# A change to a kernel

A Trainium2 kernel in Tile for eight cores. Each change is traced through the code before it is run; then its result is given, and at the end why.

## The inputs

From the reference program:

~~~python
kernel_name = 'mk_flamingo_gated_d1_seqx_r8_89dc6f'
~~~

The reference program's inputs, by name, type and shape, before any split over the cores:

~~~text
x: bfloat16 [8, 100, 256]
ctx_2048: bfloat16 [8, 1444, 256]
g_xattn: bfloat16 [1]
g_ffn: bfloat16 [1]
L0_xattn_Wq: bfloat16 [256, 2048]
L0_xattn_Wk: bfloat16 [256, 2048]
L0_xattn_Wv: bfloat16 [256, 2048]
L0_xattn_Wo: bfloat16 [2048, 256]
L0_ffn_gate_w: bfloat16 [64, 256]
L0_ffn_w_gate: bfloat16 [64, 176, 256]
L0_ffn_w_up: bfloat16 [64, 176, 256]
L0_ffn_w_down: bfloat16 [64, 256, 176]
L0_ffn_sh_gate: bfloat16 [352, 256]
L0_ffn_sh_up: bfloat16 [352, 256]
L0_ffn_sh_down: bfloat16 [256, 352]
~~~

## The kernel

This version passes the check below.

~~~python
import concourse.bass as bass
import concourse.tile as tile
from concourse import mybir
from concourse.masks import make_identity
F32 = mybir.dt.float32
BF16 = mybir.dt.bfloat16
ACT = mybir.ActivationFunctionType
ALU = mybir.AluOpType
AX = mybir.AxisListType
CORES = ("core_a", "core_b", "hbm")
S, D, NK, H, HD = 100, 256, 1444, 16, 128
E, F, EL, FS = 64, 176, 8, 352
CAP = 150
KT = 12
KLAST = NK - 11 * 128
GH = 4
GN = GH * S
FT = EL * F // 128
LO, HI = 1e-18, 1e18
SPLIT = ((0, 64), (64, 36))
def input_shard_spec():
    return {
        "x": (CORES, None, None),
        "ctx_2048": (CORES, None, None),
        "L0_ffn_w_gate": (CORES, None, None),
        "L0_ffn_w_up": (CORES, None, None),
        "L0_ffn_w_down": (CORES, None, None),
    }
def kernel(tc, ins, outs):
    nc = tc.nc
    out = outs[0]
    with (
        tc.sbuf_pool(name="big", bufs=1) as big,
        tc.sbuf_pool(name="work", bufs=2) as work,
        tc.psum_pool(name="ps_s", bufs=4) as ps_s,
        tc.psum_pool(name="ps_o", bufs=1) as ps_o,
        tc.psum_pool(name="ps_m", bufs=2) as ps_m,
    ):
        x_sb = big.tile([S, D], BF16, name="x_sb")
        ctx = big.tile([128, KT, D], BF16, name="ctx")
        ctx_d = ins["ctx_2048"][0]
        wq = [big.tile([128, 2, 512], BF16, name=f"wq{g}") for g in range(4)]
        wk = [big.tile([128, 2, 512], BF16, name=f"wk{g}") for g in range(4)]
        wv = big.tile([128, 2, H * HD], BF16, name="wv")
        wo = big.tile([128, H, D], BF16, name="wo")
        wq_d = ins["L0_xattn_Wq"][:, :].rearrange("(k p) n -> p k n", p=128)
        wk_d = ins["L0_xattn_Wk"][:, :].rearrange("(k p) n -> p k n", p=128)
        wv_d = ins["L0_xattn_Wv"][:, :].rearrange("(k p) n -> p k n", p=128)
        wo_d = ins["L0_xattn_Wo"][:, :].rearrange("(h p) n -> p h n", p=128)
        def cols(g):
            return slice(g * 512, (g + 1) * 512)
        def ctx_load(eng, a, b):
            eng.dma_start(ctx[:, a:b, :], ctx_d[a * 128 : b * 128, :].rearrange("(k p) d -> p k d", p=128))
        ones = big.tile([128, 512], BF16, name="ones")
        nc.vector.memset(ones[:], 1.0)
        nc.vector.memset(ctx[32:64, 11, :], 0.0)
        nc.vector.memset(ctx[64:128, 11, :], 0.0)
        nc.sync.dma_start(x_sb[:], ins["x"][0])
        nc.scalar.dma_start(wk[0][:], wk_d[:, :, cols(0)])
        nc.sync.dma_start(wq[0][:], wq_d[:, :, cols(0)])
        ctx_load(nc.scalar, 0, 4)
        ctx_load(nc.sync, 4, 8)
        ctx_load(nc.sync, 8, 11)
        nc.sync.dma_start(ctx[0:KLAST, 11, :], ctx_d[11 * 128 : NK, :])
        for g in range(1, 4):
            nc.sync.dma_start(wk[g][:], wk_d[:, :, cols(g)])
            nc.sync.dma_start(wq[g][:], wq_d[:, :, cols(g)])
            if g == 1:
                gsc = big.tile([128, 2], BF16, name="gsc")
                nc.sync.dma_start(gsc[:, 0:1], ins["g_xattn"][:].unsqueeze(0).to_broadcast([128, 1]))
                nc.sync.dma_start(gsc[:, 1:2], ins["g_ffn"][:].unsqueeze(0).to_broadcast([128, 1]))
                nc.sync.dma_start(wv[:, :, 0:1024], wv_d[:, :, 0:1024])
                nc.sync.dma_start(wo[:, 0:8, :], wo_d[:, 0:8, :])
        nc.sync.dma_start(wv[:, :, 1024:2048], wv_d[:, :, 1024:2048])
        nc.sync.dma_start(wo[:, 8:16, :], wo_d[:, 8:16, :])
        gw = big.tile([E, D], BF16, name="gw")
        nc.sync.dma_start(gw[:], ins["L0_ffn_gate_w"][:, :])
        wg = big.tile([128, FT, D], BF16, name="wg")
        wu = big.tile([128, FT, D], BF16, name="wu")
        wd = big.tile([128, 2, EL * F], BF16, name="wd")
        nc.sync.dma_start(
            wg[:], ins["L0_ffn_w_gate"][:, :, :].rearrange("e f d -> (e f) d").rearrange("(p t) d -> p t d", t=FT)
        )
        nc.sync.dma_start(
            wu[:], ins["L0_ffn_w_up"][:, :, :].rearrange("e f d -> (e f) d").rearrange("(p t) d -> p t d", t=FT)
        )
        for m in range(2):
            nc.sync.dma_start(
                wd[:, m, :].rearrange("p (e f) -> p e f", e=EL),
                ins["L0_ffn_w_down"][:, m * 128 : (m + 1) * 128, :].rearrange("e p f -> p e f"),
            )
        shg = big.tile([128, 3, D], BF16, name="shg")
        shu = big.tile([128, 3, D], BF16, name="shu")
        shd = big.tile([128, 2, FS], BF16, name="shd")
        for t, nm in ((shg, "L0_ffn_sh_gate"), (shu, "L0_ffn_sh_up")):
            nc.sync.dma_start(t[:, 0:2, :], ins[nm][0:256, :].rearrange("(k p) d -> p k d", p=128))
            nc.sync.dma_start(t[0:96, 2, :], ins[nm][256:352, :])
        nc.sync.dma_start(shd[:], ins["L0_ffn_sh_down"][:, :].rearrange("(k p) f -> p k f", p=128))
        mhalf = big.tile([S, 1], F32, name="mhalf")
        nc.gpsimd.memset(mhalf[:], -0.5)
        idf = big.tile([128, 128], F32, name="idf")
        make_identity(nc, idf[:])
        idb = big.tile([128, 128], BF16, name="idb")
        nc.vector.tensor_copy(idb[:], idf[:])
        onef = big.tile([128, 1], F32, name="onef")
        nc.vector.memset(onef[:], 1.0)
        pre = big.tile([1, 1], F32, name="pre")
        nc.scalar.activation(pre[:], onef[0:1, :], ACT.Exp)
        ctxT = big.tile([128, 2, KT * 128], BF16, name="ctxT")
        qkT = big.tile([128, 2, H * S], BF16, name="qkT")
        wgT = big.tile([128, 2, EL * F], BF16, name="wgT")
        wuT = big.tile([128, 2, EL * F], BF16, name="wuT")
        wdT = big.tile([128, FT, D], BF16, name="wdT")
        shgT = big.tile([128, 2, FS], BF16, name="shgT")
        shuT = big.tile([128, 2, FS], BF16, name="shuT")
        shdT = big.tile([128, 3, D], BF16, name="shdT")
        gwT = big.tile([128, 2, E], F32, name="gwT")
        xT_all = [big.tile([128, 8, 2 * n], BF16, name=f"xT_all{i}") for i, (_, n) in enumerate(SPLIT)]
        w_all = big.tile([EL, 8, 2 * S], BF16, name="w_all")
        y_all = [big.tile([128, 8, 2 * n], BF16, name=f"y_all{i}") for i, (_, n) in enumerate(SPLIT)]
        fin_all = big.tile([S, 8, D], BF16, name="fin_all")
        xT_own = [big.tile([128, 2 * n], BF16, name=f"xT_own{i}") for i, (_, n) in enumerate(SPLIT)]
        wT_own = big.tile([E, 2 * S], BF16, name="wT_own")
        y_own = [big.tile([128, 8, 2 * n], BF16, name=f"y_own{i}") for i, (_, n) in enumerate(SPLIT)]
        fin_own = big.tile([S, D], BF16, name="fin_own")
        x1 = big.tile([S, D], F32, name="x1")
        lall = big.tile([S, H], F32, name="lall")
        rall = big.tile([S, H], F32, name="rall")
        wba = [big.tile([128, 8 * n], BF16, name=f"wba{i}") for i, (_, n) in enumerate(SPLIT)]
        wkT = [big.tile([128, GH, D], BF16, name=f"wkT{i}") for i in range(2)]
        pbuf = [big.tile([128, KT, GN], BF16, name=f"pbuf{i}") for i in range(2)]
        def layernorm(src, dst, meanwhile=None):
            st = work.tile([S, 6], F32, name="bnst")
            mv = work.tile([S, 2], F32, name="bnmv")
            rs = work.tile([S, 1], F32, name="bnrs")
            nc.vector.bn_stats(st[:], src)
            nc.vector.bn_aggr(mv[:], st[:])
            nc.vector.tensor_scalar(rs[:], mv[:, 1:2], 1e-5, None, ALU.add)
            nc.gpsimd.tensor_tensor(rs[:], rs[:], mhalf[:], ALU.pow)
            if meanwhile:
                meanwhile()
            nc.vector.tensor_scalar(dst, src, mv[:, 0:1], rs[:], ALU.subtract, ALU.mult)
        def mtile(shape, dt, name):
            return ps_m.tile(shape, dt, name=name, tag="m")
        def stile(shape, dt, name):
            return ps_s.tile(shape, dt, name=name, tag="s")
        cc_cm = tc.collective(
            replica_groups=[list(range(8))],
            shared_outs=[xT_all[0][:], xT_all[1][:], w_all[:], y_all[0][:], y_all[1][:], fin_all[:]],
            sems=7,
        )
        cpv, cps = nc.vector.tensor_copy, nc.scalar.copy
        ORDER = {mybir.EngineType.PE, mybir.EngineType.Activation, mybir.EngineType.DVE}
        with cc_cm as cc:
            xn = big.tile([S, D], BF16, name="xn")
            layernorm(x_sb[:], xn[:])
            for p in pbuf:
                nc.gpsimd.memset(p[32:64, 11, :], 0.0)
                nc.gpsimd.memset(p[64:128, 11, :], 0.0)
            emat = big.tile([EL, 128], BF16, name="emat")
            nc.gpsimd.memset(emat[:], 1.0)
            nc.gpsimd.affine_select(
                out=emat[:], in_=emat[:], pattern=[[1, 128]], compare_op=ALU.is_ge, fill=0.0, base=0,
                channel_multiplier=-16,
            )
            nc.gpsimd.affine_select(
                out=emat[:], in_=emat[:], pattern=[[-1, 128]], compare_op=ALU.is_ge, fill=0.0, base=15,
                channel_multiplier=16,
            )
            one8 = big.tile([EL, 8], F32, name="one8")
            nc.vector.memset(one8[:], 1.0)
            tri = big.tile([S, S], BF16, name="tri")
            nc.gpsimd.memset(tri[:], 1.0)
            nc.gpsimd.affine_select(
                out=tri[:], in_=tri[:], pattern=[[1, S]], compare_op=ALU.is_ge, fill=0.0, base=0,
                channel_multiplier=-1,
            )
            tg = big.tile([128, 2], F32, name="tg")
            xnT = big.tile([128, 2, S], BF16, name="xnT")
            qT = [None] * 4
            def warm(n):
                for _ in range(n):
                    pt = stile([128, 512], F32, "pwarm")
                    nc.tensor.matmul(pt[:], ones[:, 0:128], ones[:], start=True, stop=True)
            def fill(n):
                pt = ps_o.tile([128, 512], F32, name="pfill", tag="ot0")
                for _ in range(n):
                    nc.tensor.matmul(pt[:], ones[:, 0:128], ones[:], start=True, stop=True)
            def xn_tr():
                pt = mtile([128, 2, 128], BF16, "ptx")
                for k in range(2):
                    nc.tensor.transpose(pt[:, k, 0:S], xn[:, k * 128 : (k + 1) * 128], idb[0:S, 0:S])
                cpv(xnT[:], pt[:, :, 0:S])
            def prep_w(g, cp=cpv):
                pw = mtile([128, 8, 128], BF16, "pw")
                for j in range(GH):
                    for k in range(2):
                        nc.tensor.transpose(pw[:, j * 2 + k, :], wk[g][:, k, j * HD : (j + 1) * HD], idb[:])
                cp(wkT[g % 2][:], pw[:].rearrange("p (j k) d -> p j (k d)", k=2))
            def prep_q(g):
                qT[g] = work.tile([128, GN], BF16, name="qT")
                step = 2 if g == 0 else GH
                for j0 in range(0, GH, step):
                    pq = mtile([128, GN], F32, "pq")
                    for j in range(j0, j0 + step):
                        for k in range(2):
                            nc.tensor.matmul(
                                pq[:, j * S : (j + 1) * S], wq[g][:, k, j * HD : (j + 1) * HD], xnT[:, k, :],
                                start=(k == 0), stop=(k == 1),
                            )
                    c = slice(j0 * S, (j0 + step) * S)
                    (cps if j0 else cpv)(qT[g][:, c], pq[:, c])
            def prep_k(g, k, cp=cpv):
                pk = mtile([128, GN], F32, "pk")
                for j in range(GH):
                    nc.tensor.matmul(
                        pk[:, j * S : (j + 1) * S], wkT[g % 2][:, j, k * 128 : (k + 1) * 128],
                        qT[g][:, j * S : (j + 1) * S], start=True, stop=True,
                    )
                cp(qkT[:, k, g * GN : (g + 1) * GN], pk[:])
            def ctx_tr(c, cp):
                pt = stile([128, 8, 128], BF16, "ptc")
                for j in range(4):
                    kt = c * 4 + j
                    for k in range(2):
                        nc.tensor.transpose(pt[:, k * 4 + j, :], ctx[:, kt, k * 128 : (k + 1) * 128], idb[:])
                cp(ctxT[:, :, c * 512 : (c + 1) * 512], pt[:].rearrange("p (k j) c -> p k (j c)", k=2))
            def score(g, kt):
                sc = stile([128, 512], F32, "sc")
                r = 128 if kt < 11 else KLAST
                for k in range(2):
                    nc.tensor.matmul(
                        sc[:, 0:GN], ctxT[:, k, kt * 128 : (kt + 1) * 128],
                        qkT[:, k, g * GN : (g + 1) * GN], start=(k == 0), stop=(k == 1),
                    )
                nc.scalar.activation(pbuf[g % 2][0:r, kt, :], sc[0:r, 0:GN], ACT.Exp, scale=HD**-0.5)
            ots = {}
            def pv(g, kt):
                if kt == 0:
                    ots[g] = [ps_o.tile([128, 512], F32, name=f"ot{m}") for m in range(2)]
                for m in range(2):
                    nc.tensor.matmul(
                        ots[g][m][:, 0:GN], ctx[:, kt, m * 128 : (m + 1) * 128], pbuf[g % 2][:, kt, :],
                        start=(kt == 0), stop=(kt == KT - 1),
                    )
            s6s, dgs, rls, oTs, uTs = {}, {}, {}, {}, {}
            def den_sum(g):
                p = pbuf[g % 2]
                s6 = work.tile([128, 6, GN], BF16, name="s6", bufs=1)
                nc.vector.tensor_add(s6[:], p[:, 0:6, :], p[:, 6:12, :])
                nc.vector.tensor_add(s6[:, 0:3, :], s6[:, 0:3, :], s6[:, 3:6, :])
                nc.vector.tensor_add(s6[:, 3, :], s6[:, 0, :], s6[:, 1, :])
                nc.vector.tensor_add(s6[:, 4, :], s6[:, 2, :], s6[:, 3, :])
                s6s[g] = s6
            def den_a(g):
                s6 = s6s[g]
                hs = slice(g * GH, (g + 1) * GH)
                pl = mtile([S, GH], F32, "pl")
                for j in range(GH):
                    nc.tensor.matmul(
                        pl[:, j : j + 1], s6[:, 4, j * S : (j + 1) * S], ones[:, 0:1], start=True, stop=True
                    )
                cpv(lall[:, hs], pl[:])
                nc.vector.reciprocal(rall[:, hs], lall[:, hs])
                dg = work.tile([S, GH, S], BF16, name="dg")
                nc.vector.tensor_mul(
                    dg[:], idb[0:S, 0:S].unsqueeze(1).to_broadcast([S, GH, S]),
                    rall[:, hs].unsqueeze(2).to_broadcast([S, GH, S]),
                )
                dgs[g] = dg
            def den_b(g):
                dg = dgs[g]
                pr = mtile([128, GN], F32, "pr")
                nc.tensor.matmul(
                    pr[:], ones[0:S, 0:128], dg[:].rearrange("p j q -> p (j q)"), start=True, stop=True
                )
                rls[g] = work.tile([128, GN], F32, name="rl")
                cps(rls[g][:], pr[:])
            def evict_o(g):
                oTs[g] = [work.tile([128, GN], BF16, name=f"oT{m}") for m in range(2)]
                step = 2 if g == 3 else GH
                for j0 in range(0, GH, step):
                    c = slice(j0 * S, (j0 + step) * S)
                    cpv(oTs[g][0][:, c], ots[g][0][:, c])
                    cps(oTs[g][1][:, c], ots[g][1][:, c])
            def u_mm(g):
                uTs[g] = work.tile([128, GN], BF16, name="uT")
                step = 2 if g == 3 else GH
                for j0 in range(0, GH, step):
                    pu = mtile([128, GN], F32, "pu")
                    for j in range(j0, j0 + step):
                        h = g * GH + j
                        for m in range(2):
                            nc.tensor.matmul(
                                pu[:, j * S : (j + 1) * S], wv[:, m, h * HD : (h + 1) * HD],
                                oTs[g][m][:, j * S : (j + 1) * S], start=(m == 0), stop=(m == 1),
                            )
                    c = slice(j0 * S, (j0 + step) * S)
                    nc.vector.tensor_mul(uTs[g][:, c], pu[:, c], rls[g][:, c])
            def px_mm(g):
                px = mtile([S, D], F32, "px")
                for j in range(GH):
                    nc.tensor.matmul(
                        px[:], uTs[g][:, j * S : (j + 1) * S], wo[:, g * GH + j, :],
                        start=(j == 0), stop=(j == GH - 1),
                    )
                nc.vector.scalar_tensor_tensor(
                    x1[:], px[:], tg[0:S, 0:1], x_sb[:] if g == 0 else x1[:], ALU.mult, ALU.add
                )
            def tr_gu(src, dst, t0, cp):
                n = min(4, FT - t0)
                pt = stile([128, 2, 4, 128], BF16, "ptw")
                for j in range(n):
                    for k in range(2):
                        nc.tensor.transpose(pt[:, k, j, :], src[:, t0 + j, k * 128 : (k + 1) * 128], idb[:])
                cp(
                    dst[:, :, t0 * 128 : (t0 + n) * 128],
                    pt[:].rearrange("p k j c -> p k (j c)")[:, :, 0 : n * 128],
                )
            def tr_d(t0, cp):
                n = min(4, FT - t0)
                pt = stile([128, 4, 2, 128], BF16, "ptd")
                for j in range(n):
                    for k in range(2):
                        nc.tensor.transpose(
                            pt[:, j, k, :], wd[:, k, :].rearrange("p (c t) -> p c t", t=FT)[:, :, t0 + j], idb[:]
                        )
                cp(wdT[:, t0 : t0 + n, :], pt[:, 0:n, :, :].rearrange("p j k d -> p j (k d)"))
            def tr_sh(src, dst, cp):
                pt = stile([128, 2, 512], BF16, "pts")
                for j in range(3):
                    r = 128 if j < 2 else 96
                    for k in range(2):
                        nc.tensor.transpose(
                            pt[:, k, j * 128 : j * 128 + r], src[0:r, j, k * 128 : (k + 1) * 128], idb[0:r, 0:r]
                        )
                cp(dst[:], pt[:, :, 0:FS])
            def tr_shd(cp):
                pt = stile([128, 3, 256], BF16, "pts2")
                for j in range(3):
                    r = 128 if j < 2 else 96
                    for k in range(2):
                        nc.tensor.transpose(
                            pt[0:r, j, k * 128 : (k + 1) * 128], shd[:, k, j * 128 : j * 128 + r], idb[:]
                        )
                cp(shdT[:, 0:2, :], pt[:, 0:2, :])
                cp(shdT[0:96, 2, :], pt[0:96, 2, :])
            def tr_gw(cp):
                pg = mtile([128, 2, E], BF16, "pg")
                for k in range(2):
                    nc.tensor.transpose(pg[:, k, :], gw[:, k * 128 : (k + 1) * 128], idb[0:E, 0:E])
                cp(gwT[:], pg[:])
            with tc.manual_schedule(engines=ORDER):
                warm(6)
                prep_w(0, cps)
                xn_tr()
                prep_q(0)
                ctx_tr(0, cps)
                prep_k(0, 0)
                prep_k(0, 1, cps)
                ctx_tr(1, cpv)
                for kt in range(4):
                    score(0, kt)
                prep_w(1)
                score(0, 4)
                score(0, 5)
                ctx_tr(2, cpv)
                score(0, 6)
                score(0, 7)
                prep_q(1)
                score(0, 8)
                score(0, 9)
                prep_k(1, 0)
                score(0, 10)
                score(0, 11)
                prep_k(1, 1)
                nc.scalar.activation(tg[:], gsc[:], ACT.Tanh)
                for g in range(4):
                    for i in range(6):
                        if g < 3:
                            score(g + 1, 2 * i)
                            score(g + 1, 2 * i + 1)
                        if i == 0 and g == 3:
                            tr_gw(cps)
                            tr_gu(wg, wgT, 0, cps)
                        if i == 0 and g > 0:
                            u_mm(g - 1)
                        pv(g, 2 * i)
                        pv(g, 2 * i + 1)
                        if i == 0:
                            if g < 2:
                                prep_w(g + 2)
                            den_sum(g)
                        if i == 1 and g > 0:
                            px_mm(g - 1)
                        if i == 2 and g < 2:
                            prep_q(g + 2)
                        if i == 3 and g < 2:
                            prep_k(g + 2, 0)
                        if i == 3:
                            den_a(g)
                        if i == 4:
                            if g < 2:
                                prep_k(g + 2, 1)
                            den_b(g)
                        if g == 3 and i == 5:
                            ok = work.tile([S, H], F32, name="ok")
                            cnt = work.tile([S, 1], F32, name="cnt")
                            nc.vector.tensor_scalar(ok[:], lall[:], LO, None, ALU.is_ge)
                            nc.vector.scalar_tensor_tensor(
                                ok[:], lall[:], HI, ok[:], ALU.is_le, ALU.mult, accum_out=cnt[:]
                            )
                            pc = mtile([1, 1], F32, "pc")
                            nc.tensor.matmul(pc[:], cnt[:], onef[0:S, :], start=True, stop=True)
                            flag = work.tile([1, 1], mybir.dt.int32, name="flag")
                            nc.vector.tensor_scalar(flag[:], pc[:], -1.0, float(S * H), ALU.mult, ALU.add)
                    evict_o(g)
                tr_gu(wg, wgT, 4, cps)
                u_mm(3)
                tr_gu(wg, wgT, 8, cpv)
                px_mm(3)
                tr_gu(wu, wuT, 0, cps)
                tr_gu(wu, wuT, 8, cps)
                tr_d(0, cps)
                fv = nc.values_load(flag[:], min_val=0, max_val=S * H)
                with tc.If(fv > 0):
                    cpv(x1[:], x_sb[:])
                    with tc.For_i(0, H, 1) as h:
                        srow = work.tile([S, 3, 482], F32, name="srow", bufs=1)
                        prow = work.tile([S, NK], BF16, name="prow", bufs=1)
                        mx = work.tile([S, 4], F32, name="mx")
                        for c in range(3):
                            w = 482 if c < 2 else NK - 964
                            sc = stile([128, 512], F32, "scx")
                            for k in range(2):
                                nc.tensor.matmul(
                                    sc[0:S, 0:w], qkT[:, k, bass.ds(h * S, S)],
                                    ctxT[:, k, c * 482 : c * 482 + w], start=(k == 0), stop=(k == 1),
                                )
                            cpv(srow[:, c, 0:w], sc[0:S, 0:w])
                        sflat = srow[:].rearrange("p c n -> p (c n)")[:, 0:NK]
                        nc.vector.reduce_max(mx[:, 0:1], sflat, axis=AX.X)
                        nc.vector.tensor_scalar(mx[:, 1:2], mx[:, 0:1], -(HD**-0.5), None, ALU.mult)
                        nc.scalar.activation(
                            prow[:], sflat, ACT.Exp, scale=HD**-0.5, bias=mx[:, 1:2], accum_out=mx[:, 2:3]
                        )
                        nc.vector.reciprocal(mx[:, 3:4], mx[:, 2:3])
                        px_ = pbuf[0]
                        for k0 in range(0, KT, 6):
                            pt = stile([128, 8, 128], BF16, "ptp")
                            for kt in range(k0, k0 + 6):
                                r = 128 if kt < 11 else KLAST
                                nc.tensor.transpose(
                                    pt[0:r, kt - k0, 0:S], prow[:, kt * 128 : kt * 128 + r], idb[0:S, 0:S]
                                )
                            n = 6 if k0 == 0 else 5
                            cpv(px_[:, k0 : k0 + n, 0:S], pt[:, 0:n, 0:S])
                            if n == 5:
                                cpv(px_[0:KLAST, 11, 0:S], pt[0:KLAST, 5, 0:S])
                        oT = work.tile([128, 2, S], BF16, name="oTx", bufs=1)
                        for m in range(2):
                            po = mtile([128, S], F32, "pox")
                            for kt in range(KT):
                                r = 128 if kt < 11 else KLAST
                                nc.tensor.matmul(
                                    po[:], ctx[0:r, kt, m * 128 : (m + 1) * 128], px_[0:r, kt, 0:S],
                                    start=(kt == 0), stop=(kt == KT - 1),
                                )
                            cpv(oT[:, m, :], po[:])
                        pu = mtile([128, S], F32, "pux")
                        for m in range(2):
                            nc.tensor.matmul(
                                pu[:], wv[:, m, bass.ds(h * HD, HD)], oT[:, m, :], start=(m == 0), stop=(m == 1)
                            )
                        uT = work.tile([128, S], BF16, name="uTx", bufs=1)
                        cpv(uT[:], pu[:])
                        px = mtile([S, D], F32, "pxz")
                        nc.tensor.matmul(px[:], uT[:], wo[:, bass.ds(h, 1), :], start=True, stop=True)
                        dx = work.tile([S, D], F32, name="dxx", bufs=1)
                        nc.vector.tensor_scalar(dx[:], px[:], mx[:, 3:4], tg[0:S, 0:1], ALU.mult, ALU.mult)
                        nc.vector.tensor_add(x1[:], x1[:], dx[:])
                xn2 = big.tile([S, D], F32, name="xn2")
                layernorm(x1[:], xn2[:], lambda: tr_gu(wu, wuT, 4, cpv))
                tr_sh(shg, shgT, cps)
                tr_sh(shu, shuT, cps)
                xnf = big.tile([128, 2, S], F32, name="xnf")
                pt = mtile([128, 2, 128], F32, "ptx2")
                for k in range(2):
                    nc.tensor.transpose(pt[:, k, 0:S], xn2[:, k * 128 : (k + 1) * 128], idf[0:S, 0:S])
                tr_d(4, cps)
                for hf, (t0, n) in enumerate(SPLIT):
                    cpv(xT_own[hf][:].rearrange("p (k t) -> p k t", k=2), pt[:, :, t0 : t0 + n])
                    cc.remote_dma_broadcast_einops(
                        xT_all[hf][:], xT_own[hf][:], remote_sem=cc.sems[0 if hf == 0 else 6], repeat="R p f -> S p R f"
                    )
                cpv(xnf[:], pt[:, :, 0:S])
                fill(1)
                plg = mtile([S, E], F32, "plg")
                for k in range(2):
                    nc.tensor.matmul(plg[:], xnf[:, k, :], gwT[:, k, :], start=(k == 0), stop=(k == 1))
                lg = big.tile([S, E], F32, name="lg")
                cpv(lg[:], plg[:])
                top = big.tile([S, 8], F32, name="top")
                nc.vector.max(top[:], lg[:])
                nmax = big.tile([S, 1], F32, name="nmax")
                nc.vector.tensor_scalar(nmax[:], top[:, 0:1], -1.0, None, ALU.mult)
                ex = big.tile([S, E], F32, name="ex")
                zs = big.tile([S, 1], F32, name="zs")
                nc.scalar.activation(ex[:], lg[:], ACT.Exp, bias=nmax[:], accum_out=zs[:])
                nc.scalar.activation(pre[:], onef[0:1, :], ACT.Silu)
                nc.vector.memset(top[:, 6:8], 3.0e38)
                rest = big.tile([S, E], F32, name="rest")
                nc.vector.match_replace(rest[:], top[:], lg[:], -3.0e38)
                msk = big.tile([S, E], BF16, name="msk")
                nc.vector.tensor_tensor(msk[:], rest[:], lg[:], ALU.not_equal)
                em = big.tile([S, E], F32, name="em")
                ts = big.tile([S, 1], F32, name="ts")
                nc.vector.scalar_tensor_tensor(em[:], ex[:], 1.0, msk[:], ALU.mult, ALU.mult, accum_out=ts[:])
                den = big.tile([S, 1], F32, name="den")
                nc.vector.scalar_tensor_tensor(den[:], zs[:], 1e-20, ts[:], ALU.mult, ALU.add)
                rden = big.tile([S, 1], F32, name="rden")
                nc.vector.reciprocal(rden[:], den[:])
                wgt = big.tile([S, E], F32, name="wgt")
                nc.vector.tensor_scalar(wgt[:], em[:], rden[:], 1e-30, ALU.mult, ALU.max)
                nc.vector.tensor_mul(wgt[:], wgt[:], msk[:])
                def route_send():
                    pwt = mtile([E, 256], F32, "pwt")
                    nc.tensor.transpose(pwt[:, 0:S], wgt[:], idf[0:S, 0:S])
                    nc.tensor.matmul(pwt[:, 128 : 128 + S], msk[:], tri[:], start=True, stop=True)
                    cpv(
                        wT_own[:].rearrange("e (i t) -> e i t", i=2),
                        pwt[:].rearrange("e (i t) -> e i t", i=2)[:, :, 0:S],
                    )
                    cc.remote_dma_broadcast_einops(
                        w_all[:], wT_own[:], remote_sem=cc.sems[1], rearrange="R (S e) t -> S e R t"
                    )
                hsh = big.tile([128, 3, S], BF16, name="hsh")
                psh = [ps_o.tile([128, 512], F32, name=f"psh{i}", tag=f"ot{i}") for i in range(2)]
                def pgu(j):
                    o = 0 if j < 2 else 2
                    return psh[j // 2][:, (j - o) * 2 * S : (j - o + 1) * 2 * S].rearrange("p (i t) -> p i t", i=2)
                def shared_mm(j):
                    r = 128 if j < 2 else 96
                    for i, wt in enumerate((shgT, shuT)):
                        for hf, (t0, n) in enumerate(SPLIT):
                            for k in range(2):
                                nc.tensor.matmul(
                                    pgu(j)[0:r, i, t0 : t0 + n], wt[:, k, j * 128 : j * 128 + r],
                                    xT_own[hf][:, k * n : (k + 1) * n], start=(k == 0), stop=(k == 1),
                                )
                def shared_ev(j):
                    r = 128 if j < 2 else 96
                    sg = work.tile([128, S], BF16, name="sgs")
                    nc.scalar.activation(sg[0:r, :], pgu(j)[0:r, 0, :], ACT.Silu)
                    nc.vector.tensor_mul(hsh[0:r, j, :], pgu(j)[0:r, 1, :], sg[0:r, :])
                z = big.tile([S, D], F32, name="z")
                def shared_down():
                    pz = mtile([S, D], F32, "pz")
                    for j in range(3):
                        r = 128 if j < 2 else 96
                        nc.tensor.matmul(pz[:], hsh[0:r, j, :], shdT[0:r, j, :], start=(j == 0), stop=(j == 2))
                    nc.vector.scalar_tensor_tensor(z[:], pz[:], tg[0:S, 1:2], x1[:], ALU.mult, ALU.add)
                cc.wait_inc(cc.sems[0], 16, acquire=[xT_all[0][:]])
                cc.wait_inc(cc.sems[6], 16, acquire=[xT_all[1][:]])
                cum = big.tile([EL, 8], F32, name="cum")
                thr = big.tile([EL, 8], F32, name="thr")
                wkeep = [big.tile([EL, 8, n], BF16, name=f"wkeep{i}") for i, (_, n) in enumerate(SPLIT)]
                xv = [t[:].rearrange("p r (k t) -> p r k t", k=2) for t in xT_all]
                def v(ap):
                    return ap.rearrange("p (r t) -> p r t", r=8)
                h0a = [big.tile([128, FT, 8 * n], BF16, name=f"h0a{i}") for i, (_, n) in enumerate(SPLIT)]
                gu = {}
                def gate_up(hf, ft):
                    gate_up_mm(hf, ft)
                    gate_up_ev(hf, ft)
                def gate_up_mm(hf, ft):
                    t0, n = SPLIT[hf]
                    N = 8 * n
                    fs = slice(ft * 128, (ft + 1) * 128)
                    pg_ = stile([128, 512], F32, "pg_")
                    pu_ = stile([128, 512], F32, "pu_")
                    for dst, wt in ((pg_, wgT), (pu_, wuT)):
                        for k in range(2):
                            nc.tensor.matmul(
                                v(dst[:, 0:N]), wt[:, k, fs], xv[hf][:, :, k, :],
                                start=(k == 0), stop=(k == 1),
                            )
                    gu[hf, ft] = (pg_, pu_)
                def gate_up_ev(hf, ft):
                    N = 8 * SPLIT[hf][1]
                    pg_, pu_ = gu.pop((hf, ft))
                    sg = work.tile([128, 512], BF16, name="sg", bufs=3)
                    nc.scalar.activation(sg[:, 0:N], pg_[:, 0:N], ACT.Silu)
                    nc.vector.tensor_mul(h0a[hf][:, ft, :], pu_[:, 0:N], sg[:, 0:N])
                def weights_count():
                    cc.wait_inc(cc.sems[1], 16, acquire=[w_all[:]])
                    cnt8 = w_all[:, :, 2 * S - 1]
                    nc.vector.tensor_tensor_scan(cum[:], one8[:], cnt8, 0.0, ALU.mult, ALU.add)
                    nc.vector.scalar_tensor_tensor(thr[:], cnt8, float(CAP), cum[:], ALU.add, ALU.subtract)
                def weights_keep(hf):
                    t0, n = SPLIT[hf]
                    nc.vector.tensor_tensor(
                        wkeep[hf][:], w_all[:, :, S + t0 : S + t0 + n],
                        thr[:].unsqueeze(2).to_broadcast([EL, 8, n]), ALU.is_le,
                    )
                    nc.vector.tensor_mul(wkeep[hf][:], wkeep[hf][:], w_all[:, :, t0 : t0 + n])
                def weights_spread(hf):
                    n = SPLIT[hf][1]
                    pb = mtile([128, 512], F32, "pb")
                    nc.tensor.matmul(
                        pb[:, 0 : 8 * n], emat[:], wkeep[hf][:].rearrange("e r t -> e (r t)"),
                        start=True, stop=True,
                    )
                    cps(wba[hf][:], pb[:, 0 : 8 * n])
                h1s, yps = {}, {}
                def weigh(hf, ft):
                    N = 8 * SPLIT[hf][1]
                    h1s[hf, ft] = work.tile([128, 512], BF16, name="h1", bufs=6)
                    nc.vector.tensor_mul(h1s[hf, ft][:, 0:N], h0a[hf][:, ft, :], wba[hf][:])
                def down(hf, ft):
                    N = 8 * SPLIT[hf][1]
                    if ft == 0:
                        yps[hf] = [ps_o.tile([128, 512], F32, name=f"yps{m}", tag=f"ot{m}") for m in range(2)]
                    for m in range(2):
                        nc.tensor.matmul(
                            yps[hf][m][:, 0:N], wdT[:, ft, m * 128 : (m + 1) * 128], h1s[hf, ft][:, 0:N],
                            start=(ft == 0), stop=(ft == FT - 1),
                        )
                def y_send(hf):
                    N = 8 * SPLIT[hf][1]
                    yo = y_own[hf][:].rearrange("p r (m t) -> p r m t", m=2)
                    cpv(yo[:, :, 0, :], v(yps[hf][0][:, 0:N]))
                    cps(yo[:, :, 1, :], v(yps[hf][1][:, 0:N]))
                    cc.remote_dma_broadcast_einops(
                        y_all[hf][:], y_own[hf][:], remote_sem=cc.sems[2 + hf], rearrange="R p S f -> S p R f"
                    )
                def acc_y(hf):
                    t0, n = SPLIT[hf]
                    acc = mtile([S, D], F32, "acc")
                    cc.wait_inc(cc.sems[2 + hf], 16, acquire=[y_all[hf][:]])
                    yv = y_all[hf][:].rearrange("p r (m t) -> p r m t", m=2)
                    for m in range(2):
                        for r in range(8):
                            nc.tensor.matmul(
                                acc[t0 : t0 + n, m * 128 : (m + 1) * 128], yv[:, r, m, :], idb[:],
                                start=(r == 0), stop=(r == 7),
                            )
                    nc.vector.scalar_tensor_tensor(
                        fin_own[t0 : t0 + n, :], acc[t0 : t0 + n, :], tg[t0 : t0 + n, 1:2], z[t0 : t0 + n, :],
                        ALU.mult, ALU.add,
                    )
                    cc.remote_dma_broadcast_einops(
                        fin_all[t0 : t0 + n, :, :], fin_own[t0 : t0 + n, :], remote_sem=cc.sems[4 + hf],
                        repeat="R p f -> S p R f",
                    )
                    cc.wait_inc(cc.sems[4 + hf], 16, acquire=[fin_all[t0 : t0 + n, :, :]])
                    nc.sync.dma_start(
                        out[:, t0 : t0 + n, :].rearrange("r p f -> p r f"), fin_all[t0 : t0 + n, :, :]
                    )
                fill(1)
                for j in range(3):
                    shared_mm(j)
                for ft in range(FT):
                    gate_up_mm(0, ft)
                    if ft == 1:
                        route_send()
                        gate_up_ev(0, 0)
                    if ft >= 1:
                        gate_up_ev(0, ft)
                    if ft == 2:
                        tr_shd(cps)
                    if ft == 3:
                        tr_d(8, cps)
                    if ft == 4:
                        weights_count()
                        weights_keep(0)
                        weights_keep(1)
                    if ft == 6:
                        weights_spread(0)
                        weights_spread(1)
                    if 7 <= ft <= 9:
                        shared_ev(ft - 7)
                    if ft >= 8:
                        weigh(0, ft - 8)
                weigh(0, 3)
                for ft in range(FT):
                    if ft + 4 < FT:
                        weigh(0, ft + 4)
                    down(0, ft)
                    if ft == 3:
                        shared_down()
                y_send(0)
                for ft in range(FT + 3):
                    if ft < FT:
                        gate_up(1, ft)
                        weigh(1, ft)
                    if ft >= 3:
                        down(1, ft - 3)
                    if ft == 6:
                        acc_y(0)
                y_send(1)
                acc_y(1)
~~~

## The check

Each version is built for the chip and then run in the instruction-level simulator with its race detector on. The run must end, and the outputs must be finite and agree with the reference within bounds. A version can fail by a data race, a semaphore race, a deadlock, NaN or inf, wrong values, a read of memory that it has not written, or a refusal by the build. The simulator fills memory that was never written with NaN and refuses most reads of bytes that still belong to an earlier tile. Tile gives a tile its slot at its first write; tiles of one tag take their slots in the order in which the code first writes them, while other ready work may be reordered; a deadlock over slots is found when the kernel is built.

## Change 1, to the kernel above

~~~diff
--- before.py
+++ after.py
@@ -191,11 +191,13 @@
                 for k in range(2):
                     nc.tensor.transpose(pt[:, k, 0:S], xn[:, k * 128 : (k + 1) * 128], idb[0:S, 0:S])
                 cpv(xnT[:], pt[:, :, 0:S])
-            def prep_w(g, cp=cpv):
+            def prep_w(g, cp=cpv, mid=None):
                 pw = mtile([128, 8, 128], BF16, "pw")
                 for j in range(GH):
                     for k in range(2):
                         nc.tensor.transpose(pw[:, j * 2 + k, :], wk[g][:, k, j * HD : (j + 1) * HD], idb[:])
+                    if mid and j == 1:
+                        mid()
                 cp(wkT[g % 2][:], pw[:].rearrange("p (j k) d -> p j (k d)", k=2))
             def prep_q(g):
                 qT[g] = work.tile([128, GN], BF16, name="qT")
@@ -209,7 +211,7 @@
                                 start=(k == 0), stop=(k == 1),
                             )
                     c = slice(j0 * S, (j0 + step) * S)
-                    (cps if j0 else cpv)(qT[g][:, c], pq[:, c])
+                    cpv(qT[g][:, c], pq[:, c])
             def prep_k(g, k, cp=cpv):
                 pk = mtile([128, GN], F32, "pk")
                 for j in range(GH):
@@ -313,10 +315,14 @@
                 for j in range(n):
                     for k in range(2):
                         nc.tensor.transpose(pt[:, k, j, :], src[:, t0 + j, k * 128 : (k + 1) * 128], idb[:])
-                cp(
-                    dst[:, :, t0 * 128 : (t0 + n) * 128],
-                    pt[:].rearrange("p k j c -> p k (j c)")[:, :, 0 : n * 128],
-                )
+                def ev(cp):
+                    cp(
+                        dst[:, :, t0 * 128 : (t0 + n) * 128],
+                        pt[:].rearrange("p k j c -> p k (j c)")[:, :, 0 : n * 128],
+                    )
+                if cp is None:
+                    return ev
+                ev(cp)
             def tr_d(t0, cp):
                 n = min(4, FT - t0)
                 pt = stile([128, 4, 2, 128], BF16, "ptd")
@@ -325,7 +331,11 @@
                         nc.tensor.transpose(
                             pt[:, j, k, :], wd[:, k, :].rearrange("p (c t) -> p c t", t=FT)[:, :, t0 + j], idb[:]
                         )
-                cp(wdT[:, t0 : t0 + n, :], pt[:, 0:n, :, :].rearrange("p j k d -> p j (k d)"))
+                def ev(cp):
+                    cp(wdT[:, t0 : t0 + n, :], pt[:, 0:n, :, :].rearrange("p j k d -> p j (k d)"))
+                if cp is None:
+                    return ev
+                ev(cp)
             def tr_sh(src, dst, cp):
                 pt = stile([128, 2, 512], BF16, "pts")
                 for j in range(3):
@@ -351,29 +361,28 @@
                     nc.tensor.transpose(pg[:, k, :], gw[:, k * 128 : (k + 1) * 128], idb[0:E, 0:E])
                 cp(gwT[:], pg[:])
             with tc.manual_schedule(engines=ORDER):
-                warm(6)
-                prep_w(0, cps)
-                xn_tr()
+                warm(5)
+                prep_w(0, cps, xn_tr)
                 prep_q(0)
-                ctx_tr(0, cps)
-                prep_k(0, 0)
-                prep_k(0, 1, cps)
-                ctx_tr(1, cpv)
+                ctx_tr(0, cpv)
+                prep_k(0, 0, cps)
+                prep_k(0, 1)
+                ctx_tr(1, cps)
                 for kt in range(4):
                     score(0, kt)
                 prep_w(1)
                 score(0, 4)
                 score(0, 5)
                 ctx_tr(2, cpv)
+                prep_q(1)
                 score(0, 6)
                 score(0, 7)
-                prep_q(1)
+                prep_k(1, 0)
                 score(0, 8)
                 score(0, 9)
-                prep_k(1, 0)
+                prep_k(1, 1)
                 score(0, 10)
                 score(0, 11)
-                prep_k(1, 1)
                 nc.scalar.activation(tg[:], gsc[:], ACT.Tanh)
                 for g in range(4):
                     for i in range(6):
@@ -420,6 +429,7 @@
                 tr_gu(wg, wgT, 8, cpv)
                 px_mm(3)
                 tr_gu(wu, wuT, 0, cps)
+                ev_wu4 = tr_gu(wu, wuT, 4, None)
                 tr_gu(wu, wuT, 8, cps)
                 tr_d(0, cps)
                 fv = nc.values_load(flag[:], min_val=0, max_val=S * H)
@@ -431,7 +441,7 @@
                         mx = work.tile([S, 4], F32, name="mx")
                         for c in range(3):
                             w = 482 if c < 2 else NK - 964
-                            sc = stile([128, 512], F32, "scx")
+                            sc = ps_o.tile([128, 512], F32, name="scx", tag="ot0")
                             for k in range(2):
                                 nc.tensor.matmul(
                                     sc[0:S, 0:w], qkT[:, k, bass.ds(h * S, S)],
@@ -447,7 +457,7 @@
                         nc.vector.reciprocal(mx[:, 3:4], mx[:, 2:3])
                         px_ = pbuf[0]
                         for k0 in range(0, KT, 6):
-                            pt = stile([128, 8, 128], BF16, "ptp")
+                            pt = ps_o.tile([128, 8, 128], BF16, name="ptp", tag="ot1")
                             for kt in range(k0, k0 + 6):
                                 r = 128 if kt < 11 else KLAST
                                 nc.tensor.transpose(
@@ -480,7 +490,7 @@
                         nc.vector.tensor_scalar(dx[:], px[:], mx[:, 3:4], tg[0:S, 0:1], ALU.mult, ALU.mult)
                         nc.vector.tensor_add(x1[:], x1[:], dx[:])
                 xn2 = big.tile([S, D], F32, name="xn2")
-                layernorm(x1[:], xn2[:], lambda: tr_gu(wu, wuT, 4, cpv))
+                layernorm(x1[:], xn2[:], lambda: ev_wu4(cpv))
                 tr_sh(shg, shgT, cps)
                 tr_sh(shu, shuT, cps)
                 xnf = big.tile([128, 2, S], F32, name="xnf")
@@ -494,7 +504,7 @@
                         xT_all[hf][:], xT_own[hf][:], remote_sem=cc.sems[0 if hf == 0 else 6], repeat="R p f -> S p R f"
                     )
                 cpv(xnf[:], pt[:, :, 0:S])
-                fill(1)
+                tr_shd(cpv)
                 plg = mtile([S, E], F32, "plg")
                 for k in range(2):
                     nc.tensor.matmul(plg[:], xnf[:, k, :], gwT[:, k, :], start=(k == 0), stop=(k == 1))
@@ -502,6 +512,7 @@
                 cpv(lg[:], plg[:])
                 top = big.tile([S, 8], F32, name="top")
                 nc.vector.max(top[:], lg[:])
+                ev_wd8 = tr_d(8, None)
                 nmax = big.tile([S, 1], F32, name="nmax")
                 nc.vector.tensor_scalar(nmax[:], top[:, 0:1], -1.0, None, ALU.mult)
                 ex = big.tile([S, E], F32, name="ex")
@@ -510,6 +521,7 @@
                 nc.scalar.activation(pre[:], onef[0:1, :], ACT.Silu)
                 nc.vector.memset(top[:, 6:8], 3.0e38)
                 rest = big.tile([S, E], F32, name="rest")
+                ev_wd8(cpv)
                 nc.vector.match_replace(rest[:], top[:], lg[:], -3.0e38)
                 msk = big.tile([S, E], BF16, name="msk")
                 nc.vector.tensor_tensor(msk[:], rest[:], lg[:], ALU.not_equal)
@@ -603,7 +615,7 @@
                         wkeep[hf][:], w_all[:, :, S + t0 : S + t0 + n],
                         thr[:].unsqueeze(2).to_broadcast([EL, 8, n]), ALU.is_le,
                     )
-                    nc.vector.tensor_mul(wkeep[hf][:], wkeep[hf][:], w_all[:, :, t0 : t0 + n])
+                    nc.vector.tensor_tensor(wkeep[hf][:], wkeep[hf][:], w_all[:, :, t0 : t0 + n], ALU.mult)
                 def weights_spread(hf):
                     n = SPLIT[hf][1]
                     pb = mtile([128, 512], F32, "pb")
@@ -657,9 +669,9 @@
                     nc.sync.dma_start(
                         out[:, t0 : t0 + n, :].rearrange("r p f -> p r f"), fin_all[t0 : t0 + n, :, :]
                     )
-                fill(1)
                 for j in range(3):
                     shared_mm(j)
+                warm(2)
                 for ft in range(FT):
                     gate_up_mm(0, ft)
                     if ft == 1:
@@ -667,19 +679,13 @@
                         gate_up_ev(0, 0)
                     if ft >= 1:
                         gate_up_ev(0, ft)
-                    if ft == 2:
-                        tr_shd(cps)
-                    if ft == 3:
-                        tr_d(8, cps)
+                    if 1 <= ft <= 3:
+                        shared_ev(ft - 1)
                     if ft == 4:
                         weights_count()
                         weights_keep(0)
-                        weights_keep(1)
                     if ft == 6:
                         weights_spread(0)
-                        weights_spread(1)
-                    if 7 <= ft <= 9:
-                        shared_ev(ft - 7)
                     if ft >= 8:
                         weigh(0, ft - 8)
                 weigh(0, 3)
@@ -687,8 +693,12 @@
                     if ft + 4 < FT:
                         weigh(0, ft + 4)
                     down(0, ft)
+                    if ft == 2:
+                        weights_keep(1)
                     if ft == 3:
                         shared_down()
+                    if ft == 6:
+                        weights_spread(1)
                 y_send(0)
                 for ft in range(FT + 3):
                     if ft < FT:
~~~

### Trace

1. Hunks in order.
   - `prep_w` gains `mid`, called after j=1 (PSUM tag m, 2 slots).
   - `prep_q` copies both halves with `cpv`.
   - `tr_gu` and `tr_d` may return their eviction as `ev` (tag s, 4 slots).
   - Prologue: `warm(5)`, `prep_w(0, cps, xn_tr)`, swapped copy engines, and `prep_q(1)`, `prep_k(1,0)`, `prep_k(1,1)` earlier.
   - `ev_wu4` is taken before the If. In the If, `scx` and `ptp` move from tag s to ot0 and ot1. `layernorm` calls `ev_wu4(cpv)`.
   - `fill(1)` becomes `tr_shd(cpv)`. `tr_d(8, None)` is issued after `max` and evicted before `match_replace`.
   - `weights_keep` spells its multiply as `tensor_tensor(..., ALU.mult)`.
   - The second `fill(1)` goes and `warm(2)` follows `shared_mm`. `shared_ev` moves from ft 7..9 to 1..3. `weights_keep(1)` and `weights_spread(1)` move into the down loop.

2. PSUM space. Banks are 4 (s) + 2 (ot0, ot1) + 2 (m) = 8, the whole PSUM by the Trainium skill's PSUM page. The re-tagged `scx` is 512×4 = 2048 B and `ptp` is 8×128×2 = 2048 B, one bank each. The bank count stays 8. No SBUF tile is added.

3. Does `mid` cycle on tag m? First writes run pw (j=0), ptx, then pq. Two slots hold pw and ptx together. PE order is pw j0 and j1, ptx, pw j2 and j3, pq. pq needs a freed slot: pw is freed by the ACT copy, which needs only pw j2 and j3, already ahead on PE; ptx is freed by `cpv(xnT[:], ...)`, which needs only ptx. The xn transposes wait for `layernorm`, which depends on no PE work. Neither slot wait leads back to pq, so there is no cycle. The two tiles sit in different banks, so interleaved transposes cannot clear each other's bits.

4. Prologue data. `prep_q(0)` writes qT[0] columns 0:200 and 200:400, both on DVE, before `prep_k(0,0)`. `prep_k` reads wkT[0], written by `cps`. qkT for k=0 comes from ACT and for k=1 from DVE, both ahead of `score(0,0)`. `ctx_tr(0)` fills ctxT 0:512 for kt 0..3, `ctx_tr(1)` 512:1024 for 4..7, `ctx_tr(2)` 1024:1536 for 8..11, and `ctx_tr(2, cpv)` still precedes `score(0, 8)`. ACT carries the copy of `ctx_tr(1)` before the first Exp; that copy needs PE transposes that come before the scores on PE. It closes.

5. Earlier group 1. `prep_w(1)` writes wkT[1], then `prep_q(1)` qT[1], then `prep_k(1,0)` and `prep_k(1,1)`. The first user is `score(1,0)` in the g=0 trip, after both. qT has two buffers: qT[2] at g=0, i=2 takes qT[0]'s, whose last reader `prep_k(0,1)` is long past. Each tag-m tile here is evicted by the copy issued right after it, so at most two are live.

6. Closures. `ev` in `tr_gu` captures that call's own `pt`, `n`, `dst`, `t0`, and its parameter `cp` shadows the outer None. `if cp is None: return ev` skips the copy; otherwise `ev(cp)` runs at once. For `tr_gu(wu, wuT, 4, None)`, n = min(4, 11−4) = 4, so columns 512:1024 of wuT. `tr_d(8, None)` has n = 3, so wdT[8:11]. Later assignments to `pt` or `n` in other scopes do not touch these.

7. The held wu4 tile. Tag s tiles run wu0, wu4, wu8, d0, then shg, shu, d4, pts2. wu4 keeps one of four slots across the If. Could the If or later work starve? Inside, `scx` now asks for ot0 and `ptp` for ot1, so the loop needs no s slot. If slots are taken in strict rotation, the first tile needing wu4's slot is shu, four later; `tr_sh(shu, ...)` follows `ev_wu4(cpv)` in code, and that DVE copy needs only PE work done before the If. No wait goes backwards. wuT's middle third is complete before any `gate_up_mm`.

8. The ot tags inside the loop. Each had held `ots[3]`, last read by `evict_o(3)` before the If. Per trip, c=0, 1, 2 each write `scx` and then `cpv(srow[...])`; with one slot the next matmul waits for that copy, which does not wait for the next matmul. `ptp` likewise has k0=0 and 6, each drained at once. In the second, only rows 0:36 of block 5 are written and only `pt[0:KLAST, 5, 0:S]` is read, so no unwritten PSUM is read. H trips repeat this, with the back edge a full barrier. The next ot0 tile is `psh`, after the If.

9. Router section. `tr_shd(cpv)` needs shd, its DMA and idb; shdT[0:96,2] and [:,0:2] are written on DVE from PSUM, a legal read. d8 is the ninth tile of the step 7 sequence and, if slots are taken in strict rotation, wants shg's slot, freed by an ACT copy ahead. DVE runs cpv(lg), max, nmax, memset, `ev_wd8`, match_replace. PE runs plg, then the d8 transposes, which do not wait for max. So `ev_wd8` is satisfiable, and wdT[8:11] precedes `down(0, 8)`.

10. `shared_ev` earlier. `shared_mm(0..2)` stands before `warm(2)` and the loop on PE, so psh is complete by ft=1. psh[0] holds j=0 in columns 0:200 and j=1 in 200:400; psh[1] holds j=2. Each k pair is closed before the next opens in the bank, so a first-matmul flag clears no open sum. ACT reads j=1 of the bank while DVE may want j=0: could that collide? Same-bank accesses by two engines within a tensor are serialized by Tile. `down(0, 0)` then takes ot0 and ot1 after `shared_ev(2)`, which lies ahead. hsh is ready for `shared_down`.

11. Tag s around `warm(2)`. The tiles run d8, warm, warm, pg0, pu0, pg1, pu1. The four gate tiles fill all four slots: pg1 and pu1 need the warm slots, freed by PE completion alone. ft=2 needs pg0 and pu0, freed by `gate_up_ev(0, 0)` at ft=1. `route_send` at ft=1 comes before that on DVE; its PE part needs wgt and msk, produced by DVE work without gate tiles. No cycle. With tr_shd and tr_d(8) gone from the loop, nothing else asks for tag s there.

12. Weights for half 1. `weights_count` at ft=4 waits for sems[1] ≥ 16 with w_all acquired and makes thr. `weights_keep(1)` at down ft=2 reads both, later than that. `weights_spread(1)` at down ft=6 reads wkeep[1]; its pb is 8×36 = 288 columns. It takes a tag-m slot after pz (ft=3), which DVE drains into z. wba[1] is written on ACT before `weigh(1, 0)`. The new spelling has the operand order of the earlier `tensor_tensor(..., ALU.is_le)` and multiplies the same operands.

13. Semaphores and the removed fills. No send, wait or sems index changes. `fill` wrote only its own scratch tile in ot0, which nobody read; psh is written afresh with start=True.

14. Weighing. The riskiest new access is the wu4 PSUM tile held across the If and loop. It is closed by `scx` and `ptp` moving to ot0 and ot1, and by `ev_wu4(cpv)` preceding `tr_sh(shu, ...)`. Next is the interleaved ptx in `prep_w`, closed by two slots and independent copies. No fault was found; the forecast is a pass, with residual doubt in the builder's handling of a tile live over a control-flow block.

Verdict before the run: it passes the check (chance of passing: 91 in 100).

### Result

The version passed the check.

## Why change 1 passed

A near version deadlocked:

~~~text
concourse.bass_interp.DeadlockException: Deadlock detected!
Tile scx_977 (needed by I-960, BassTileConditionalBlock from kernel.py::436) is waiting for a slot of tag 's' of pool 'ps_s' (bufs=4); only 1 of that tag's slots is held (by ptw_919), but this control-flow block can't start until as many are free as its body uses.
If the tiles on a line above must be live at the same time, raise bufs= for their tag or give some of them another tag.
Core 0, ins I-1053, InstBNStats from kernel.py::136 deadlocked waiting for instruction I-1048, InstTensorTensor from kernel.py::491 to complete in instruction I-1053
[cut]
~~~

From that version to this one:

~~~diff
--- before.py
+++ after.py
@@ -442,5 +442,5 @@
                         for c in range(3):
                             w = 482 if c < 2 else NK - 964
-                            sc = stile([128, 512], F32, "scx")
+                            sc = ps_o.tile([128, 512], F32, name="scx", tag="ot0")
                             for k in range(2):
                                 nc.tensor.matmul(
@@ -458,5 +458,5 @@
                         px_ = pbuf[0]
                         for k0 in range(0, KT, 6):
-                            pt = stile([128, 8, 128], BF16, "ptp")
+                            pt = ps_o.tile([128, 8, 128], BF16, name="ptp", tag="ot1")
                             for kt in range(k0, k0 + 6):
                                 r = 128 if kt < 11 else KLAST
@@ -672,5 +672,5 @@
                 for j in range(3):
                     shared_mm(j)
-                fill(1)
+                warm(2)
                 for ft in range(FT):
                     gate_up_mm(0, ft)
~~~

The place most likely to break is the wu4 PSUM tile. `ev_wu4 = tr_gu(wu, wuT, 4, None)` writes it before `with tc.If(fv > 0):`, and its only eviction, `ev_wu4(cpv)`, runs inside `layernorm` after the block. It therefore holds one of the four slots of tag `s` across the whole block.

The near version kept `scx` and `ptp` on tag `s`. Its message says that scx, needed by the `BassTileConditionalBlock`, waits for a slot of tag `s` in `ps_s` (bufs=4). One slot is held, by a `ptw` tile, and the block "can't start until as many are free as its body uses". `ptw` is the name that `tr_gu` gives its tile; the un-evicted wu4 is likely the one meant. The block waits for that slot, while the eviction that frees it comes after the block. The message also shows `InstBNStats` waiting for `InstTensorTensor`, likely `layernorm` behind the block's last update of `x1`.

In this version `sc = ps_o.tile([128, 512], F32, name="scx", tag="ot0")` and `pt = ps_o.tile([128, 8, 128], BF16, name="ptp", tag="ot1")` leave the body asking for no `s` slot. Tags ot0 and ot1 were last held by `ots[3]`, which `evict_o(3)` reads before the block.

On a chip. No chip run of this version is shown, and a pass in the simulator leaves that open.

The trace in hindsight. The forecast was right. Steps 7 and 8 decided it: wu4 stays held over the block, and the block needs no `s` slot. Neither states the block-entry rule that the message gives; step 7 asks only whether the block or later work starves.

The result settles step 14's doubt about a tile live over a control-flow block, and step 3's question about ptx between the halves of pw. Step 14's residual doubt rested on unknown builder behaviour.

To carry over. When a PSUM tile's eviction is deferred past a Tile `If` block, check that the block's body asks for no more slots of that tile's tag than stay free while it is held.
